# A change to a kernel

A Trainium2 kernel in raw Bass. Each change is traced through the code before it is run; then its result is given, and at the end why.

## The inputs

From the reference program:

~~~python
kernel_name = 'mk_perceiver_d2_seqx_r8_75a08e'
~~~

The reference program's inputs, by name, type and shape:

~~~text
x: float32 [8, 32, 256]
ctx_2048: float32 [8, 512, 256]
mask_BxS2_bk0: bool [8, 512]
L0_xattn_ln_w: float32 [256]
L0_xattn_ln_b: float32 [256]
L0_xattn_wq: float32 [2048, 256]
L0_xattn_wq_scale: float32 []
L0_xattn_q_in_scale: float32 [256]
L0_xattn_wqx: float32 [2048, 256]
L0_xattn_wqx_scale: float32 []
L0_xattn_qx_in_scale: float32 [256]
L0_xattn_wk: float32 [1024, 256]
L0_xattn_wk_scale: float32 []
L0_xattn_k_in_scale: float32 [256]
L0_xattn_wv: float32 [1024, 256]
L0_xattn_wv_scale: float32 []
L0_xattn_v_in_scale: float32 [256]
L0_xattn_w_kv_x: float32 [2048, 256]
L0_xattn_qln_w: float32 [128]
L0_xattn_qln_b: float32 [128]
L0_xattn_kln_w: float32 [128]
L0_xattn_kln_b: float32 [128]
L0_xattn_qxln_w: float32 [128]
L0_xattn_qxln_b: float32 [128]
L0_xattn_kxln_w: float32 [128]
L0_xattn_kxln_b: float32 [128]
L0_xattn_wproj: float32 [256, 4096]
L0_xattn_proj_w_scale: float32 []
L0_xattn_proj_in_scale: float32 []
L0_xattn_proj_smooth: float32 [4096]
L0_attn_Wxproj: float32 [129, 256]
L0_attn_Winproj: float32 [64, 256]
L0_attn_Woutproj: float32 [256, 64]
L0_attn_conv_w: float32 [256, 1, 4]
L0_attn_conv_b: float32 [256]
L0_attn_A_log: float32 [64]
L0_attn_D: float32 [256]
L0_ffn_Wr: float32 [256, 8]
L0_ffn_Wg: float32 [8, 256, 256]
L0_ffn_Wu: float32 [8, 256, 256]
L0_ffn_Wd: float32 [8, 256, 256]
L1_attn_Wq: float32 [256, 256]
L1_attn_Wk: float32 [256, 64]
L1_attn_Wv: float32 [256, 64]
L1_attn_Wo: float32 [256, 256]
L1_ffn_lut: float32 [16]
L1_ffn_gate_idx: int32 [688, 256]
L1_ffn_up_idx: int32 [688, 256]
L1_ffn_down_idx: int32 [256, 688]
~~~

## The kernel

This version passes the check below. Parts that the changes do not touch are left out, as marked.

~~~python
from contextlib import ExitStack
import concourse.bass as bass
from concourse import mybir
fp32 = mybir.dt.float32
fp32r = mybir.dt.float32r
bf16 = mybir.dt.bfloat16
u16 = mybir.dt.uint16
u8 = mybir.dt.uint8
i32 = mybir.dt.int32
ALU = mybir.AluOpType
ACT = mybir.ActivationFunctionType
AX = mybir.AxisListType.X
DS = bass.DynSlice
B, S, C, NK = 8, 32, 256, 512
# ... lines 15 to 17 left out
NH = G * HPG
# ... lines 19 to 32 left out
for _name, _w in [("ln_w", CT), ("ln_b", CT), ("in_scale", 4 * CT), ("qln_w", 1), ("qln_b", 1), ("kln_w", 1),
# ... lines 34 to 36 left out
    COL[_name] = slice(_n, _n + _w)
# ... lines 38 to 40 left out
for _name, _w in [("ident", 128), ("ones", 128), ("center", 128), ("mixed", S), ("cos", S), ("sin", S), ("iota", LUTN)]:
    CONST[_name] = slice(_n, _n + _w)
# ... lines 43 to 97 left out
def build(nc, io, out):
    ctx = ExitStack()
    with ctx:
# ... lines 101 to 174 left out
        dve_step, act_step, pool_step = sem("dve_step"), sem("act_step"), sem("pool_step")
# ... lines 176 to 198 left out
        st_full, scaled, sum_read, mxf_ready, tr_full, m_ready, mb_full = (sem(n) for n in (
            "st_full", "scaled", "sum_read", "mxf_ready", "tr_full", "m_ready", "mb_full"))
        shifted, p_ready, psum_ready, sum_full, r_ready, pctx, px_ready = (sem(n) for n in (
            "shifted", "p_ready", "psum_ready", "sum_full", "r_ready", "pctx", "px_ready"))
        v_full, v_read, catx_ready, proj_out = (sem(n) for n in ("v_full", "v_read", "catx_ready", "proj_out"))
        bits_ready, lut_leaf, lut_term = (sem(n) for n in ("bits_ready", "lut_leaf", "lut_term"))
# ... lines 205 to 297 left out
        def loop_pe(pe, turn, mix_core, scores_core):
            def step(b, k, pair=None, prev=True, more=True, late_pair=None, scored=False):
# ... lines 300 to 304 left out
                if prev and more:
                    mix(b - 1, 1 - k, 1)
                    total(b - 1)
                    spread(b)
                elif prev:
# ... lines 310 to 312 left out
                    total(b - 1)
# ... lines 314 to 325 left out
            def scores(b, k, tiles=range(KT)):
                pe.wait_ge(ctx_split, b + 1)
                pe.wait_ge(A_split, b + 1)
                if not (isinstance(b, int) and b < 2):
                    pe.wait_ge(sum_read, b - 1)
# ... lines 331 to 345 left out
            def keys(b, k, tiles=range(KT)):
                pe.wait_ge(ctx_split, b + 1)
                for t in tiles:
                    n = 4 * b + t
                    for hf in range(2):
                        if not (isinstance(b, int) and n == 0):
                            pe.wait_ge(sq_ready, 2 * n + hf - 1)
                        last = product(bank(hf), k, t, wk_hi[:, :, hf * 512:hf * 512 + 512],
                                       wk_lo[:, :, hf * 512:hf * 512 + 512])
# ... lines 355 to 374 left out
            def mix(b, k, c, tiles=range(KT)):
                if c == 0:
                    pe.wait_ge(p_ready, b + 1)
                    pe.wait_ge(ld_ctx[k], 8 * (b - k) + 16)
                    if not (isinstance(b, int) and b in (0, B - 1)):
                        pe.wait_ge(px_ready, 2 * b)
# ... lines 381 to 385 left out
                if t == KT - 1:
                    last.then_inc(pctx, 1)
            def total(b):
                pe.wait_ge(psum_ready, b + 1)
                pe.wait_ge(scaled, 4 * KT * 2 - 1 if isinstance(b, int) and b == B - 1 else 4 * b + 7)
                nc.tensor.matmul(bank(2), ones, ps2[:, 0, :], start=True, stop=True).then_inc(sum_full, 1)
            def project_core(parts):
                pe.wait_ge(ring_read["act"], reads("act", RING_AT["mix4"] + 4))
                o = bank(6, TT, C)
                for part in parts:
                    pe.wait_ge(wpc_split, part + 1)
                    pe.wait_ge(catc_ready, part + 1)
                    for i in range(4 * part, 4 * part + 4):
                        for j in range(TT):
                            cat = catc[:, i, j * 128:j * 128 + 128]
                            nc.tensor.matmul(o[:, j, :], cat, wpc_hi[:, i, :], start=i == 0 and j == 0, stop=False,
                                             skip_group_check=True)
                            last = nc.tensor.matmul(o[:, j, :], cat, wpc_lo[:, i, :], start=False, stop=i == NH - 1,
                                                    skip_group_check=True)
                if i == NH - 1:
                    last.then_inc(core_full, 1)
            def project_out(j, heads, after):
                pe.wait_ge(catx_ready, after)
                for i in heads:
                    if j == 0 and i % 4 == 0:
                        pe.wait_ge(wpx_split, i // 4 + 1)
                    cat = catx[:, i, j * 128:j * 128 + 128]
                    nc.tensor.matmul(bank(j)[:, 0:C], cat, wpx_hi[:, i, :], start=i == 0, stop=False)
                    last = nc.tensor.matmul(bank(j)[:, 0:C], cat, wpx_lo[:, i, :], start=False, stop=i == NH - 1)
                if i == NH - 1:
                    last.then_inc(proj_out, 1)
            def values(p, hf):
                if hf == 0:
                    pe.wait_ge(px_ready, 4 * p + 4)
                    pe.wait_ge(v_read, 2 * p + 1)
                else:
                    pe.wait_ge(scaled, 28 if isinstance(p, int) and p == 2 else 8 * p + 16)
                for g in range(4 * hf, 4 * hf + 4):
                    for c in range(CT):
                        last = nc.tensor.matmul(bank(3 if hf else 7)[:, (g % 4) * 128:(g % 4 + 1) * 128],
                                                wvT[:, c, g * D:(g + 1) * D], px[:, c, 2 * g:2 * g + 2, :],
                                                start=c == 0, stop=c == CT - 1)
                last.then_inc(v_full, 1)
            turn(4)
            pe.wait_ge(wk_split, 1)
            pe.wait_ge(proj_read, chunk_reads(5, 1))
            keys(0, 0, range(1))
            scores_core(4)
            keys(0, 0, range(1, 2))
            mix_core(3)
            keys(0, 0, range(2, 3))
            scores(0, 0, range(1))
            mix_core(4)
            keys(0, 0, range(3, KT))
            scores(0, 0, range(1, 2))
            keys(1, 1, range(1))
            scores(0, 0, range(2, KT))
            project_core((0,))
            maxima(0)
            keys(1, 1, range(1, 2))
            spread(0)
            keys(1, 1, range(2, 3))
            project_core((1,))
            keys(1, 1, range(3, KT))
            project_core((2,))
            pe.wait_ge(ld_wvT, 16)
            scores(1, 1, range(2))
            project_core((3,))
            scores(1, 1, range(2, KT))
            step(1, 1, scored=True)
            with pe.Fori(1, 3) as i:
                step(2 * i, 0)
                step(2 * i + 1, 1, pair=i - 1)
            def values_of(k, nb, groups):
                for g in groups:
                    for c in range(CT):
                        last = nc.tensor.matmul(bank(nb)[:, g * 64:(g + 1) * 64], wvT[:, c, g * D:(g + 1) * D],
                                                px[:, c, 2 * g:2 * g + 2, k * S:(k + 1) * S],
                                                start=c == 0, stop=c == CT - 1)
                last.then_inc(v_full, 1)
# ... lines 466 to 481 stand in the diff
            if b:
                act.wait_ge(st_full, 4 * b)
            nc.scalar.activation(A_hi, A[:, b, :, :], ACT.Copy).then_inc(A_hi_ready, 1)
        def loop_act(act, self_step, read_queries, core_exponentials, smooth):
            def split_context(b, k):
                act.wait_ge(ld_ctxT[k], 8 * (b - k) + 16)
                nc.scalar.activation(ctx_hi[k], ctxT[k], ACT.Copy).then_inc(ctx_hi_ready, 1)
            def squares(b, k, t):
                n = 4 * b + t
                if t == 0 and not (isinstance(b, int) and b < 2):
                    act.wait_ge(krs_ready, b - 1)
                for hf in range(2):
                    act.wait_ge(kx_full, 2 * n + hf + 1)
                    if not (isinstance(b, int) and n == 0):
                        act.wait_ge(sq_ready, 2 * n + hf - 1)
                    for g in range(4):
                        last = nc.scalar.activation(sq[:, (4 * hf + g) * D:(4 * hf + g + 1) * D],
                                                    bank(hf)[:, g * D:(g + 1) * D], ACT.Square,
                                                    accum_out=ssq[:, k, t, 4 * hf + g:4 * hf + g + 1])
                    last.then_inc(sq_ready, 1)
            def key_rstd(b, k):
                act.wait_ge(sq_ready, 8 * b + 8)
                if not (isinstance(b, int) and b == 0):
                    act.wait_ge(krs_ready, b)
                self_step(nc.scalar.activation(krs0, ssq[:, k], ACT.Ln, scale=1.0 / D, bias=eps))
                nc.scalar.activation(krs0, krs0, ACT.Exp, scale=-0.5).then_inc(krstd_ready, 1)
            def step(b, k, prev=True, more=True, next_context=True):
                if b == 0:
                    squares(1, 1, 0)
                if more:
                    split_A(act, b + 1)
                if b:
                    for m in range(3):
                        leaf(act, b - 1, m)
                if prev and more:
                    inverse(b - 1)
                if next_context:
                    split_context(b + 2, k)
                if more:
                    for t in range(1 if b == 0 else 0, KT):
                        squares(b + 1, 1 - k, t)
                    key_rstd(b + 1, 1 - k)
                exponentials(b, k)
                if prev and not more:
                    inverse(b - 1)
            def exponentials(b, k):
                act.wait_ge(shifted, b + 1)
                nc.scalar.activation(sS[k], sS[k], ACT.Exp, scale=SCALE).then_inc(p_ready, 1)
            def inverse(b):
                act.wait_ge(sum_full, b + 1)
                self_step(nc.scalar.activation(R, bank(2), ACT.Ln))
                nc.scalar.activation(R, R, ACT.Exp, scale=-1.0).then_inc(r_ready, 1)
            read_queries()
            core_exponentials(0)
            squares(0, 0, 0)
            squares(0, 0, 1)
            core_exponentials(1)
            smooth(0)
            squares(0, 0, 2)
            split_context(1, 1)
            squares(0, 0, 3)
            key_rstd(0, 0)
            smooth(1)
            step(0, 0, prev=False)
            step(1, 1)
            step(2, 0)
            step(3, 1)
            act.wait_ge(ld_wpx, 16)
            act.wait_ge(beta_turned, 1)
            for i in range(4):
                nc.scalar.activation(wpx_hi[:, 4 * i:4 * i + 4, :], wpx[:, 4 * i:4 * i + 4, :], ACT.Copy)\
                    .then_inc(wpx_hi_ready, 1)
            step(4, 0)
# ... lines 555 to 560 stand in the diff
        def leaf(act, k, m):
            if k == 0:
                act.wait_ge(bits_ready, m + 1)
            elif k == 1:
                act.wait_ge(lut_term, m + 1)
            else:
                act.wait_ge(lut_added[m], 16 * (k - 1))
            nc.scalar.activation(lutt[:, m, :], low_bit[:, m, :], ACT.Identity, scale=lut_gap[:, k:k + 1],
                                 bias=col("lut", 2 * k)).then_inc(lut_leaf, 1)
        def term(dve, k, m):
            dve.wait_ge(lut_leaf, 3 * k + m + 1)
            nc.vector.scalar_tensor_tensor(lutt[:, m, :] if k else lutw[:, m, :], idx[:, m, :], float(2 * k),
                                           lutt[:, m, :], ALU.is_equal, ALU.mult).then_inc(lut_term, 1)
        def add_terms(pool, k):
            for m in range(3):
                pool.wait_ge(lut_term, 3 * k + m + 1)
                pool.dma_start(lutw[:, m, :], lutt[:, m, :], accum_op=ALU.add).then_inc(lut_added[m], 16)
        def loop_pool(pool, self_step):
            pool.wait_ge(proj_full, 6)
            for m in range(3):
                pool.dma_start(idx[:, m, :], io["idx"][:, m, :]).then_inc(ld_idx[m], 16)
            pool.wait_ge(ld_wpc, 16)
            pool.wait_ge(low_full, 1)
            for i in range(4):
                nc.gpsimd.tensor_copy(wpc_hi[:, 4 * i:4 * i + 4, :], wpc[:, 4 * i:4 * i + 4, :]).then_inc(wpc_hi_ready, 1)
            for k in range(1, LUT_STEPS):
                add_terms(pool, k)
            self_step(nc.gpsimd.memset(nt[:, 30:31], 0.0))
            nc.gpsimd.memset(nt[:, 30:31], 0.0).then_inc(loop_over, 1)
        def lo_of_A(dve, b):
            dve.wait_ge(A_hi_ready, b + 1)
            nc.vector.tensor_tensor(A_lo[:, b, :, :], A[:, b, :, :], A_hi, ALU.subtract).then_inc(A_split, 1)
        def lo_of_context(dve, b, k):
            dve.wait_ge(ctx_hi_ready, b + 1)
            nc.vector.tensor_tensor(ctx_lo[k], ctxT[k], ctx_hi[k], ALU.subtract).then_inc(ctx_split, 1)
        def low_bits(dve, self_step, m):
            dve.wait_ge(ld_idx[m], 16)
            self_step(nc.vector.tensor_scalar(low_bit[:, m, :].bitcast(u16), idx[:, m, :].bitcast(u16), 0x0101, None,
                                              ALU.bitwise_and))
        def even_part(m):
            packed = idx[:, m, :].bitcast(u16)
            nc.vector.tensor_scalar(packed, packed, 0xFEFE, None, ALU.bitwise_and).then_inc(bits_ready, 1)
        def loop_dve(dve, self_step, quantize_core):
            def score_tiles(b, k):
                for t in range(KT):
                    n = 4 * b + t
                    dve.wait_ge(st_full, n + 1)
                    if t == 0 and b >= 2:
                        dve.wait_ge(pctx, 2 * b - 2)
                    nc.vector.tensor_tensor(sS[k][:, t, :].rearrange("p (g q) -> p g q", g=G), score_bank(b, t, G, 64),
                                            krs[:, k, t, :].unsqueeze(2).broadcast_to([128, G, 64]), ALU.mult)\
                        .then_inc(scaled, 1)
                    if t > 0:
                        dve.wait_ge(scaled, n + 1)
                        top = nc.vector.tensor_tensor(mx, sS[k][:, 0, :] if t == 1 else mx, sS[k][:, t, :], ALU.max)
                        if t < KT - 1:
                            self_step(top)
                        else:
                            top.then_inc(mxf_ready, 1)
            def split_weights():
                for i in range(4):
                    dve.wait_ge(wpx_hi_ready, i + 1)
                    nc.vector.tensor_tensor(wpx_lo[:, 4 * i:4 * i + 4, :], wpx[:, 4 * i:4 * i + 4, :],
                                            wpx_hi[:, 4 * i:4 * i + 4, :], ALU.subtract).then_inc(wpx_split, 1)
            def step(b, k, pair=None, next_context=True, late_pair=None):
# ... lines 626 to 639 stand in the diff
                if pair is not None:
                    read_values(pair, 0)
                    quantize_values(pair, 0)
                if next_context:
                    lo_of_context(dve, b + 2, k)
                if b == 4:
                    split_weights()
                term(dve, b - 1, 1)
                if pair is not None:
                    read_values(pair, 1)
                    quantize_values(pair, 1)
                term(dve, b - 1, 2)
                if late_pair is not None:
                    for hf in range(2):
                        read_values(late_pair, hf)
                        quantize_values(late_pair, hf)
                key_scale(b + 1, 1 - k)
            def low_of_core_weights(i):
                dve.wait_ge(wpc_hi_ready, i + 1)
                nc.vector.tensor_tensor(wpc_lo[:, 4 * i:4 * i + 4, :], wpc[:, 4 * i:4 * i + 4, :],
                                        wpc_hi[:, 4 * i:4 * i + 4, :], ALU.subtract).then_inc(wpc_split, 1)
            def first_step():
                quantize_core(0)
                low_of_core_weights(0)
                lo_of_context(dve, 1, 1)
                low_of_core_weights(1)
                key_scale(0, 0)
                score_tiles(0, 0)
                turn_beta()
                maxima(0)
                low_of_core_weights(2)
                quantize_core(1)
                quantize_core(2)
                low_of_core_weights(3)
                lo_of_A(dve, 1)
                quantize_core(3)
                shift(0, 0)
                key_scale(1, 1)
            def add_core():
                dve.wait_ge(core_full, 1)
                nc.vector.scalar_tensor_tensor(x, bank(6, TT, C), pscale, x, ALU.mult, ALU.add).then_inc(core_added, 1)
            def turn_beta():
                dve.wait_ge(catc_ready, 1)
                self_step(nc.vector.transpose(betaT.rearrange("p j t -> p (j t)"), beta.rearrange("p j t -> p (j t)")))
                nc.vector.tensor_copy(offset, betaT.rearrange("p j (b s) -> p b j s", b=B)[:, :, :, 0])\
                    .then_inc(beta_turned, 1)
                dve.wait_ge(beta_turned, 1)
            def key_scale(b, k):
                dve.wait_ge(sq_ready, 8 * b + 8)
                self_step(nc.vector.tensor_scalar(kvar, ssq[:, k], 1.0 / D, EPS, ALU.mult, ALU.add))
                dve.wait_ge(krstd_ready, b + 1)
                self_step(nc.vector.tensor_tensor(knt, krs0, krs0, ALU.mult))
                self_step(nc.vector.scalar_tensor_tensor(knt, knt, -0.5, kvar, ALU.mult, ALU.mult))
                nc.vector.scalar_tensor_tensor(krs[:, k], knt, 1.5, krs0, ALU.add, ALU.mult).then_inc(krs_ready, 1)
                dve.wait_ge(krs_ready, b + 1)
            def sums(b, k):
                dve.wait_ge(p_ready, b + 1)
                if not (isinstance(b, int) and b == 0):
                    dve.wait_ge(sum_full, b)
                self_step(nc.vector.tensor_tensor(ps2, sS[k][:, 0:2, :], sS[k][:, 2:4, :], ALU.add))
                nc.vector.tensor_tensor(ps2[:, 0, :], ps2[:, 0, :], ps2[:, 1, :], ALU.add).then_inc(psum_ready, 1)
            def maxima(b):
                dve.wait_ge(tr_full, b + 1)
                self_step(nc.vector.tensor_reduce(mcol, bank(4, 4, 128), AX, ALU.max))
                self_step(nc.vector.tensor_tensor(mbeta, mcol, offset[:, b, :], ALU.add))
                nc.vector.tensor_tensor(mshift, mbeta, offset[:, b, :], ALU.subtract).then_inc(m_ready, 1)
            def shift(b, k):
                dve.wait_ge(mb_full, b + 1)
                nc.vector.tensor_tensor(sS[k], sS[k], bank(4).unsqueeze(1).broadcast_to([128, KT, 512]), ALU.subtract)\
                    .then_inc(shifted, 1)
            def normalise(b, k):
                dve.wait_ge(r_ready, b + 1)
                nc.vector.scalar_tensor_tensor(nm, bank(2), -1.0, R, ALU.mult, ALU.mult).then_inc(sum_read, 1)
                dve.wait_ge(sum_read, b + 1)
                self_step(nc.vector.scalar_tensor_tensor(R, nm, 2.0, R, ALU.add, ALU.mult))
                dve.wait_ge(pctx, 2 * b + 2)
                if k == 0 and not (isinstance(b, int) and b == 0):
                    dve.wait_ge(v_full, b)
                for c in range(CT):
                    nc.vector.tensor_tensor(px[:, c, :, k * S:(k + 1) * S], bank(5 + c, NH, S),
                                            R.rearrange("p (a q) -> p a q", a=NH), ALU.mult).then_inc(px_ready, 1)
            def read_values(p, hf):
                dve.wait_ge(v_full, 2 * p + hf + 1)
                if p or hf:
                    dve.wait_ge(catx_ready, 2 * p + hf)
                src = bank(3 if hf else 7, 8, 64)
                y = y_q.rearrange("p (a q) -> p a q", a=8)
                nc.vector.tensor_tensor(y, src, inv_smooth[:, NH + 8 * hf:NH + 8 * hf + 8].unsqueeze(2)
                                        .broadcast_to([128, 8, 64]), ALU.mult).then_inc(v_read, 1)
            def quantize_values(p, hf):
                heads = slice(8 * hf, 8 * hf + 8)
                dve.wait_ge(v_read, 2 * p + hf + 2)
                self_step(nc.vector.tensor_scalar(y_q, y_q, FP8_MAX, -FP8_MAX, ALU.min, ALU.max))
                dst = catx[:, heads, DS(2 * S * p, 2 * S)]
                self_step(nc.vector.tensor_scalar(e_q.bitcast(u16), y_q.bitcast(u16), 0x7F80,
                                                  None, ALU.bitwise_and))
                self_step(nc.vector.tensor_scalar(m_q, e_q, FP8_MIN_NORMAL, ROUND, ALU.max,
                                                  ALU.mult))
                self_step(nc.vector.tensor_tensor(y_q, y_q, m_q, ALU.add))
                nc.vector.tensor_tensor(dst, y_q.rearrange("p (a q) -> p a q", a=8),
                                        m_q.rearrange("p (a q) -> p a q", a=8), ALU.subtract)\
                    .then_inc(catx_ready, 1)
            nc.vector.memset(nt[:, 29:30], 0.0).then_inc(v_read, 1)
            first_step()
            step(1, 1)
            step(2, 0)
            step(3, 1, pair=0)
            step(4, 0)
            step(5, 1, pair=1)
            step(6, 0, next_context=False, late_pair=2)
            score_tiles(7, 1)
            sums(6, 0)
# ... lines 752 to 759 stand in the diff
                n = heads.stop - heads.start
                y, e, m = (v[:, 0:n * S] for v in (y_q, e_q, m_q))
                self_step(nc.vector.tensor_tensor(y.rearrange("p (a q) -> p a q", a=n), bank(nb, NH, S)[:, heads, :],
                                                  inv_smooth[:, NH + heads.start:NH + heads.stop].unsqueeze(2)
                                                  .broadcast_to([128, n, S]), ALU.mult))
                self_step(nc.vector.tensor_scalar(y, y, FP8_MAX, -FP8_MAX, ALU.min, ALU.max))
                self_step(nc.vector.tensor_scalar(e.bitcast(u16), y.bitcast(u16), 0x7F80, None, ALU.bitwise_and))
                self_step(nc.vector.tensor_scalar(m, e, FP8_MIN_NORMAL, ROUND, ALU.max, ALU.mult))
                self_step(nc.vector.tensor_tensor(y, y, m, ALU.add))
                nc.vector.tensor_tensor(catx[:, heads, b * S:(b + 1) * S], y.rearrange("p (a q) -> p a q", a=n),
                                        m.rearrange("p (a q) -> p a q", a=n), ALU.subtract).then_inc(catx_ready, 1)
            term(dve, LUT_STEPS, 1)
            term(dve, LUT_STEPS, 2)
            dve.wait_ge(r_ready, 8)
            self_step(nc.vector.scalar_tensor_tensor(nm, bank(2), -1.0, R, ALU.mult, ALU.mult))
            self_step(nc.vector.scalar_tensor_tensor(R, nm, 2.0, R, ALU.add, ALU.mult))
            dve.wait_ge(pctx, 16)
            for c in range(CT):
                nc.vector.tensor_tensor(px[:, c, :, S:2 * S], mix_bank(7, c, NH, S), R.rearrange("p (a q) -> p a q", a=NH),
# ... lines 779 to 790 stand in the diff
        o_ = [0]
        def ssm(*dims):
            n = 1
            for d in dims:
                n *= d
            view = buf("moe", *dims, skip=o_[0])
            o_[0] += n
            return view
        w_ssm, w_ssmo = buf("ssmw", CT, 4 * SSM), buf("ssmw", C, skip=4 * CT * SSM)[0:SSM, :]
        hpad, xc, diagD = buf("hpad", CT, B, S + 3), ssm(CT, T), ssm(CT, 128)
        sx, sy, sz, su, sa = (ssm(T)[0:SSM, :] for _ in range(5))
        wr = buf("ssmw", CT, NE, skip=4 * CT * SSM + C)
        assert o_[0] <= 2 * 2 * CT * T, o_
        wgu = [buf(name, 2, CT * C, skip=2 * k * CT * C) for name in ("gu_a", "gu_b") for k in range(2)]
        wdn = buf("down", NE, CT * C)
        wgu_lo = [buf(name, 2, CT * C, skip=2 * k * CT * C, dtype=fp32r) for name in ("gu_a", "gu_b") for k in range(2)]
        wgu_hi = [buf("gu_hi", 2, CT * C, skip=2 * k * CT * C, dtype=fp32r) for k in range(2)]
        hT_hi, hT_lo = buf("hT_hi", CT, T, dtype=fp32r), buf("hT_lo", CT, T, dtype=fp32r)
        hT_hi_ready, hT_split, gu_hi_ready, gu_split = (sem(n) for n in (
            "hT_hi_ready", "hT_split", "gu_hi_ready", "gu_split"))
        sg = [buf("moe", CT, T, skip=2 * k * CT * T) for k in range(2)]
        am = [buf("moe", CT, T, skip=(2 * k + 1) * CT * T) for k in range(2)]
        mask = buf("mask", TT, NK)
        negm = buf("mask", TT, NK, skip=TT * NK)
        mask_u8 = buf("maskraw", TT, NK, dtype=u8)
        mask_raw = buf("maskraw", TT, NK // 4, dtype=i32)
        pr = buf("probs", TT, NK)
        pT = buf("probs", TT, KT * 128, skip=TT * NK)
        r_ = [0]
        def rot(*dims):
            n = 1
            for d in dims:
                n *= d
            view = buf("rot", *dims, skip=r_[0])
            r_[0] += n
            return view
        wq_r, wk_r, wv_r, wo_r = rot(CT, 512), rot(2 * CT, 128), rot(CT, 256), rot(2, C)
        qr = buf("rotact", 4, T)
        kr, kt2 = buf("rotact", T, skip=2048), buf("rotact", T, skip=2304)
        kr_kt2 = buf("rotact", 2, T, skip=2048)
        vr = buf("rotact", TT, 256, skip=2560)
        rs_ = buf("probs", 32, 32)
        rp_ = buf("rotact", 32, 32, skip=3072)
        oT = buf("probs", 2, T, skip=1024)
        sgf, hm = buf("ffn", IT, T), buf("ffn", IT, T, skip=IT * T)
        ld_w = {n: sem("ld_" + n) for n in ("ssm", "keysT", "keys", "mask", "rot")}
        ld_e, ld_down = [sem(f"ld_experts{n}") for n in range(4)], sem("ld_down")
        first_ready, x_ready, turned, hT_ready, diag_d, hpad_zero = (sem(n) for n in (
            "first_ready", "x_ready", "turned", "hT_ready", "diag_d", "hpad_zero"))
        ssm_p, conv_ready, ssm_x, soft_in, soft_out, decay, hm_ready, ssm_out_full = (sem(n) for n in (
            "ssm_p", "conv_ready", "ssm_x", "soft_in", "soft_out", "decay", "hm_ready", "ssm_out_full"))
        route_full, gap_ready, gap_tanh, gu_full, silu_ready, act_ready, down_full, moe_added = (sem(n) for n in (
            "route_full", "gap_ready", "gap_tanh", "gu_full", "silu_ready", "act_ready", "down_full", "moe_added"))
        mask_ready, sc_full, sc_shift, sc_exp, pt_full, pt_ready, read_full = (sem(n) for n in (
            "mask_ready", "sc_full", "sc_shift", "sc_exp", "pt_full", "pt_ready", "read_full"))
        qkv_full, rot_ready, v_ready, rsc_full, rsc_shift, rsc_exp, rp_ready, rmix_full, oT_ready, wo_full = (
            sem(n) for n in ("qkv_full", "rot_ready", "v_ready", "rsc_full", "rsc_shift", "rsc_exp", "rp_ready",
                             "rmix_full", "oT_ready", "wo_full"))
        ffn_full, ffn_silu, ffn_ready, ffn_out, stored = (sem(n) for n in (
            "ffn_full", "ffn_silu", "ffn_ready", "ffn_out", "stored"))
        oT_ready_act, pt_ready_act = sem("oT_ready_act"), sem("pt_ready_act")
        XC = {"proj": 1, "ssm": 2, "moe": 3, "read": 5, "rot": 7, "ffn": 9}
        ITEMS = [(e, (0, 1)) for e in range(NE - 2)] + [(e, (j,)) for j in range(TT) for e in (NE - 2, NE - 1)]
        def tokens(halves):
            return slice(128 * halves[0], 128 * halves[-1] + 128)
        def same_place(n):
            return n - 2 if n < 8 else n - 4
        def gate_bank(n):
            return {8: 6, 9: 0}.get(n, 2 * (n % 2))
        TURNED = {(1, 0): 5, (1, 1): 6, (2, 0): 6, (2, 1): 3, (3, 0): 2, (3, 1): 3, (4, 0): 4, (4, 1): 3, (5, 0): 1, (5, 1): 1}
        SCORED, PROBED, READ, KEYED, ASKED, VALUED = (6, 7), (0, 1), (2, 3), (6, 1), (7, 2), (0, 3)
        MIXED, PROJECTED = ((0, 1, 2, 3), (4, 5, 6, 7)), (0, 4)
        HIDDEN, SUMMED = ((2, 3, 6, 7), (0, 4, 2, 3)), (5, 6)
        FFN_PARTS = ((0, 4), (4, 6))
        def tail_sync(sp):
            sp.wait_ge(st_full, 28)
            sp.dma_start(w_ssm, io["ssm_in"]).then_inc(ld_w["ssm"], 16)
            sp.dma_start(w_ssmo, io["ssm_out"]).then_inc(ld_w["ssm"], 16)
            sp.dma_start(wr, io["router"]).then_inc(ld_w["ssm"], 16)
            sp.wait_ge(kx_full, 64)
# ... lines 871 to 897 left out
        def tail_pe(pe):
# ... lines 899 to 941 left out
            def gate_up(n):
# ... lines 943 to 951 left out
                for i in range(2):
                    o = bank(gate_bank(n) + i, CT, T)
                    for m in range(CT):
                        for c in range(CT):
                            w = slice(c * C + m * 128, c * C + m * 128 + 128)
# ... lines 957 to 1025 left out
            def rotary_inputs(j):
                t = slice(128 * j, 128 * j + 128)
# ... lines 1028 to 1086 left out
            def ffn_in(j, p, m):
                t = slice(128 * j, 128 * j + 128)
# ... lines 1089 to 1126 left out
        def tail_act(act, step):
# ... lines 1128 to 1154 left out
            for j in range(TT):
                t = slice(128 * j, 128 * j + 128)
# ... lines 1157 to 1212 left out
            def ffn_silus(j, p):
                t = slice(128 * j, 128 * j + 128)
# ... lines 1215 to 1234 left out
        def tail_dve(dve, step):
# ... lines 1236 to 1305 left out
            for j in range(TT):
                t = slice(128 * j, 128 * j + 128)
# ... lines 1308 to 1428 left out
            def rotate_keys(j):
                t = slice(128 * j, 128 * j + 128)
# ... lines 1431 to 1436 left out
            def rotate_queries(j):
                t = slice(128 * j, 128 * j + 128)
# ... lines 1439 to 1442 left out
            def rotary_shift(j):
                m = slice(16 * j, 16 * j + 16)
# ... lines 1445 to 1450 left out
            def rotary_sums(j):
                m = slice(16 * j, 16 * j + 16)
# ... lines 1453 to 1455 left out
            def rotary_weights(j):
                m = slice(16 * j, 16 * j + 16)
# ... lines 1458 to 1463 left out
            def ffn_products(j, p):
                t = slice(128 * j, 128 * j + 128)
# ... lines 1466 to 1536 left out
        def _(pe):
# ... lines 1538 to 1554 left out
            def project(n, quarters=range(4)):
                pe.wait_ge(xs_ready, SCALED.index(VARIANT[n]) + 1)
                pe.wait_ge(ld_chunk[n % 2], 16 * (n // 2 + 1))
                for q in quarters:
                    j, hf = q // 2, q % 2
# ... lines 1560 to 1565 left out
                    for c in range(CT):
                        last = nc.tensor.matmul(bank(q), xs[:, VARIANT[n], c, j * 128:j * 128 + 128],
                                                wch[n % 2][:, c, hf * 512:hf * 512 + 512],
# ... lines 1569 to 1647 left out
        def _(act):
# ... lines 1649 to 1656 left out
            def read_chunk(n, quarters=range(4)):
                for q in quarters:
                    j, hf = q // 2, q % 2
# ... lines 1660 to 1665 left out
                    nc.scalar.activation(dst[:, j, hf * 512:hf * 512 + 512], bank(q), ACT.Copy,
# ... lines 1667 to 1759 left out
        def _(dve):
# ... lines 1761 to 1811 left out
            def read_chunk(n, quarters):
# ... lines 1813 to 1815 left out
                for q in quarters:
                    j, hf = q // 2, q % 2
                    dve.wait_ge(proj_full, 4 * n + q + 1)
                    nc.vector.tensor_scalar(dst[:, j, hf * 512:hf * 512 + 512], bank(q),
# ... lines 1820 to 1879 left out
            low_bits(dve, step, 0)
# ... lines 1881 to 1884 left out
            even_part(0)
# ... lines 1886 to 1891 left out
            low_bits(dve, step, 1)
# ... lines 1893 to 1924 left out
            even_part(1)
# ... lines 1926 to 2008 left out
~~~

## The check

Each version is built for the chip and then run in the instruction-level simulator with its race detector on. The run must end, and the outputs must be finite and agree with the reference within bounds. A version can fail by a data race, a semaphore race, a deadlock, NaN or inf, wrong values, a read of memory that it has not written, or a refusal by the build. The simulator fills memory that was never written with NaN and refuses most reads of bytes that still belong to an earlier tile.

## Change 1, to the kernel above

~~~diff
--- before.py
+++ after.py
@@ -466,16 +466,18 @@
             step(6, 0, late_pair=2)
             step(7, 1, more=False)
             pe.wait_ge(sq_ready, 8 * B)
+            project_out(0, range(8), 4)
             mix(7, 1, 0)
+            pe.wait_ge(sum_read, 7)
+            total(7)
             mix(7, 1, 1)
-            total(7)
             pe.wait_ge(px_ready, 14)
             pe.wait_ge(shifted, 8)
             values_of(0, 4, range(G))
-            project_out(0, range(NH), 4)
             pe.wait_ge(px_ready, 16)
             for hf in range(2):
                 values_of(1, 6 if hf else 5, range(4 * hf, 4 * hf + 4))
+            project_out(0, range(8, NH), 4)
             project_out(1, range(8), 8)
             project_out(1, range(8, NH), 9)
         def split_A(act, b):
@@ -555,6 +557,7 @@
             step(5, 1)
             step(6, 0, next_context=False)
             step(7, 1, more=False, next_context=False)
+            act.wait_ge(px_ready, 14)
             inverse(7)
             nc.scalar.activation(nt[:, 31:32], nt[:, 0:1], ACT.Copy).then_inc(loop_over, 1)
         LUT_STEPS = 6
@@ -626,14 +629,13 @@
                 score_tiles(b, k)
                 if b == 1:
                     add_core()
+                    low_bits(dve, self_step, 2)
+                    even_part(2)
                     lo_of_context(dve, 2, 0)
+                    dve.wait_ge(bits_ready, 3)
                 lo_of_A(dve, b + 1)
                 sums(b - 1, 1 - k)
                 maxima(b)
-                if b == 1:
-                    low_bits(dve, self_step, 2)
-                    even_part(2)
-                    dve.wait_ge(bits_ready, 3)
                 term(dve, b - 1, 0)
                 shift(b, k)
                 normalise(b - 1, 1 - k)
@@ -752,8 +754,8 @@
             maxima(7)
             shift(7, 1)
             term(dve, LUT_STEPS, 0)
+            sums(7, 1)
             normalise(6, 0)
-            sums(7, 1)
             dve.wait_ge(core_added, 1)
             def quantize_heads(b, nb, heads):
                 dve.wait_ge(catx_ready, 6 if b == 6 else 7 + heads.start // 8)
@@ -779,12 +781,12 @@
                                         ALU.mult).then_inc(px_ready, 1)
             dve.wait_ge(v_full, 7)
             quantize_heads(6, 4, slice(0, NH))
+            for hf in range(2):
+                dve.wait_ge(v_full, 8 + hf)
+                quantize_heads(7, 6 if hf else 5, slice(8 * hf, 8 * hf + 8))
             dve.wait_ge(proj_out, 1)
             nc.vector.scalar_tensor_tensor(x[:, 0, :], bank(0)[:, 0:C], pscale, x[:, 0, :], ALU.mult, ALU.add)\
                 .then_inc(first_ready, 1)
-            for hf in range(2):
-                dve.wait_ge(v_full, 8 + hf)
-                quantize_heads(7, 6 if hf else 5, slice(8 * hf, 8 * hf + 8))
             dve.wait_ge(catx_ready, 9)
             nc.vector.memset(nt[:, 29:30], 0.0).then_inc(loop_over, 1)
         keysT_all, keys_all = buf("keysT", CT, B, NK), buf("keys", B, KT, C)
~~~

### Trace

1. Hunks in order.
 - PE tail: `project_out(0, ...)` is split into heads 0-7 (before `mix(7, 1, 0)`) and 8-15 (after `values_of(1, ...)`). `total(7)` moves between the two mixes, behind a new `sum_read` 7 wait. Banks 0, 2, 4, 5, 6 and `mix_bank(7, c)`.
 - ACT: new `px_ready` 14 wait before `inverse(7)`; buffer `R`.
 - DVE step b=1: `low_bits`/`even_part` of m=2 move ahead of `lo_of_context(2, 0)`, the `bits_ready` 3 wait after it.
 - DVE tail: `sums(7, 1)` before `normalise(6, 0)`; `ps2`, `psum_ready`.
 - DVE tail: `quantize_heads(7, ...)` before the `proj_out` wait and the `x[:, 0, :]` update.

2. Is the first half of `project_out(0)` ready that early? It reads `catx[:, i, 0:128]`, which is batches 0-3, pairs 0 and 1. `catx_ready` rises by 1 per half: 2 after pair 0, 4 after pair 1, 6 after pair 2. The wait of 4 covers both pairs. Heads 0-7 need `wpx_split` 1 and 2, given by `split_weights()` in DVE step 4. Pair 2 meanwhile writes columns 128-191, which are disjoint.

3. Is bank 0 free? Its key products are read by ACT's `squares`; `pe.wait_ge(sq_ready, 8 * B)` gives 64, all of them. Score tiles of batch 7, whatever bank they take, are bounded too: `mxf_ready` follows all 32 `scaled`, and the `tr_full`/`mb_full` work of batch 7 has to be issued in step 7, since none is issued later. The inner wait is in left-out lines.

4. Can the half-finished bank 0 group be disturbed? The Trainium skill says a first matmul clears bits only over its own bank and quadrants. Between the halves PE writes bank 2 (`total`), 4, 5, 6 and `mix_bank(7, c)`. The definition of that last one is left out. However, the old code wrote bank 0 by `project_out(0)` before `px_ready` 16, while mix 7 could still be unread, so neither mix bank is 0 in a passing kernel. The second half starts at i=8 with `start=False` and accumulates; only i=15 increments `proj_out`.

5. Does `sums(7, 1)` overtake anything? It waits `p_ready` 8 and `sum_full` 7, so `total(6)` has read `ps2`. It shares no bytes with `normalise(6)`, which uses `nm`, `R`, `px`. Can it wait for ever? ACT's step 7 runs `exponentials(7)` before `inverse(6)`; that needs `shifted` 8, from the `shift(7, 1)` issued earlier on DVE. `total(6)` is in PE's step 7. No cycle through `normalise(6)`.

6. `psum_ready` 8 no longer implies that `normalise(6)` has read bank 2. May `total(7)` overwrite it? `normalise(b)` gives `sum_read` one each, so b=6 gives 7, and `pe.wait_ge(sum_read, 7)` precedes `total(7)`. ACT's read in `inverse(6)` is covered as well, as `normalise(6)` waited `r_ready` 7. `normalise(6)` reaches `sum_read` without `mix(7, 1, 1)`, so PE is released.

7. `inverse(7)` writes `R`, which `normalise(6)` refines and reads in two `px` products. `px_ready` is 2 per batch: 14 after batch 6. The added ACT wait closes the overlap; 15 and 16 need `r_ready` 8, so no circularity. DVE's tail then waits `r_ready` 8 and `pctx` 16, the latter after `mix(7, 1, 1)`.

8. End of the tail, by hand. `values_of(0, 4)` makes `v_full` 7; DVE quantizes batch 6, `catx_ready` 7. PE waits `px_ready` 16, gives `v_full` 8 and 9; DVE gives `catx_ready` 8 and 9, with waits 7 and 8 inside guarding `y_q` and `m_q`. PE issues heads 8-15 of j=0, needing only 4, then `proj_out` 1. DVE waits for it after the quantizing; PE never waits on `first_ready` in these printed lines. It terminates. Banks 5 and 6 were freed by `px_ready` 14, bank 4 by `shifted` 8.

9. `first_ready` is now raised after the quantizing, and its `x` update is followed by `catx_ready` 9, which no longer comes after it. Tail readers have `first_ready` itself to wait on; their lines, and most of the loads in `tail_sync`, are left out.

10. In step b=1, `low_bits` waits `ld_idx[2]`, from Pool's early loads. `even_part(2)` rewrites `idx` after `self_step` on the read. `bits_ready` reaches 3 earlier, which ACT's `leaf(0, 2)` needs; the DVE wait of 3 precedes `term(0, 2)`. `lo_of_context(2, 0)` needs `ctx_hi_ready` 3 from ACT step 0, which has no leaf.

11. Weighing: every order dropped by moving `sums(7, 1)` is restored by a printed wait, and the counts agree. The riskiest access is `inverse(7)` overwriting `R`, closed by `act.wait_ge(px_ready, 14)`. What remains is hidden tail code relying on the old order. The forecast is a pass.

Verdict before the run: it passes the check (chance of passing: 84 in 100).

### Result

The version passed the check. It also gave the right result on a Trainium2 chip.

## Why change 1 passed

A near version failed with a data race:

~~~text
RaceCondition: Single-core race (core 0)
WRITE(vecs_dt.float32) without proper synchronization with prior op READ(vecs_dt.float32) which is DVE instruction #530, but this WRITE is only synchronized with DVE instructions through #527.
Prior Instruction I-4201 : DVE TensorTensor out=[dt.float32@px_dt.float32_set+1024:[[2048, 128], [64, 16], [1, 32]]] in=[dt.float32@PS_set+3072:[[4096, 128], [1, 512]], dt.float32@vecs_dt.float32_set+1024:[[2560, 128], [1, 512]]] op=AluOpType.mult  update:S[px_ready]++1
[cut]
~~~

From that version to this one:

~~~diff
--- before.py
+++ after.py
@@ -558,4 +558,5 @@
             step(6, 0, next_context=False)
             step(7, 1, more=False, next_context=False)
+            act.wait_ge(px_ready, 14)
             inverse(7)
             nc.scalar.activation(nt[:, 31:32], nt[:, 0:1], ACT.Copy).then_inc(loop_over, 1)
~~~

The riskiest place is `R`. `inverse(7)` writes it on ACT, while `normalise(6, 0)` on DVE still refines it and reads it in two `px` products.

With `sums(7, 1)` moved ahead of `normalise(6, 0)`, `psum_ready` 8 no longer stands behind those products. The other route to `sum_full` 8, `pe.wait_ge(sum_read, 7)` before `total(7)`, covers only the `nm` instruction, which comes first in `normalise`. After it come the `R` refinement and the products for c=0 and c=1.

The near version's message fits this count. Ordering reaches DVE #527, likely `nm`, while the pending read is #530, a `px` product. It reads `PS_set+3072`, which is bank 6 (3072 / 512) and so c=1, together with `vecs` +1024, likely `R`. The printed part does not name the writer; it is likely the first activation in `inverse(7)`.

`act.wait_ge(px_ready, 14)` closes it: two increments for each of batches 0 to 6 give 14, and increments 15 and 16 need `r_ready` 8, which `inverse(7)` itself gives. In the kernel before the change, `sums(7, 1)` followed `normalise(6, 0)` on DVE, so `sum_full` 8 came after the products. The rule, that a wait orders only work up to the increment it counts, is read from the code and the message.

The trace in hindsight. Step 7 decided it: it named `R`, the two `px` products and the added wait, and recounted 14 correctly; step 6 gave the matching bank 2 guard, `sum_read` 7. No step's conclusion proves false, though step 9 is worded against itself: the increment of `catx_ready` to 9 now comes before the `x` update, and only the wait for 9 follows it. Step 4 did without the left-out `mix_bank` definition by a sound argument: the old `project_out(0, range(NH), 4)` stood before `px_ready` 16. Step 3 leaned on left-out lines for its inner wait, and step 9 for the tail readers. The pass settles, for the runs made, step 9's doubt about the later `first_ready` and step 11's about hidden tail code.

To carry over. When a producer block moves ahead of another block on one engine, list every buffer whose reuse its semaphore had protected, and check that a replacement wait counts the last reader of each, not just the first instruction of the block.
